# Per-image centroid clustering, exponentially weighted residual, 1x1 convolution, bias and ReLU

A Trainium2 kernel in raw Bass, and a series of changes to it. Each change is traced through the code, then its result is given.

Each of eight images is split into three units of 512 positions, and every engine runs its own instruction stream over the images: some unrolled, the rest in a `Fori` loop of two images per pass. While TensorE, VectorE, ScalarE and GpSimd finish image `b` (gather the cluster mean, subtract, scale by `alpha`, add `X`), the first three also prepare image `b + 1`: similarities, a first-maximum one-hot, cluster sums and averages. The convolution trails by `LAG` = 2 units and adds three products of high and low parts of `W` and `y` in the two `main` banks, from which ScalarE writes `OUT` and the sync engine stores it. `X`, `XS`, `Z`, `YH`, `YL`, `ohT` and `OUT` are double-buffered by parity. Semaphores order the work between engines, most with thresholds that `Step.times` computes from the image number.

## The reference

~~~python
import numpy as np
import jax
import jax.numpy as jnp
def _softmax(x, axis=-1):
    return jax.nn.softmax(x, axis=axis)
def _gelu(x):
    return jax.nn.gelu(x, approximate=True)
def _silu(x):
    return jax.nn.silu(x)
def _sigmoid(x):
    return jax.nn.sigmoid(x)
def _layernorm(x, axis=-1, eps=1e-05):
    m = jnp.mean(x, axis=axis, keepdims=True)
    v = jnp.var(x, axis=axis, keepdims=True)
    return (x - m) / jnp.sqrt(v + eps)
def _scatter_add(tgt, idx, src, axis=0):
    return tgt.at[idx].add(src)
def _segment_sum(src, seg, n):
    return jax.ops.segment_sum(src, seg, n)
kernel_name = 'mk_conv_seq_d1_conv_nchw1024_r2_447b41'
def setup_inputs(seed: int=0):
    np.random.seed(seed)
    _w = jnp.asarray
    def _rec_inputs():
        import jax
        import jax.numpy as jnp
        _gk = jax.random.key(seed)
        x = -4.65e-05 + 0.9999 * jax.random.normal(jax.random.fold_in(_gk, 1), (8, 512, 32, 48), jnp.float32)
        return x
    x = _rec_inputs()
    def _L0_conv_setup():
        import jax, jax.numpy as jnp
        import numpy as np
        EPS = 1e-12
        key = jax.random.key(seed)
        k1, k2, k3, k4 = jax.random.split(key, 4)
        B, C, H, W_sp = (8, 512, 32, 48)
        N = 40
        x = jax.random.normal(k1, (B, C, H, W_sp), dtype=jnp.float32)
        centroids = jax.random.normal(k2, (N, C), dtype=jnp.float32)
        W = jax.random.normal(k3, (C, C), dtype=jnp.float32) * 0.02
        b = jax.random.normal(k4, (C,), dtype=jnp.float32) * 0.02
        return {'x': x, 'centroids': centroids, 'W': W, 'b': b}
    _L0_conv_all = _L0_conv_setup()
    _L0_conv_in = {k: v for k, v in _L0_conv_all.items() if k in ('centroids', 'W', 'b')}
    del _L0_conv_all
    return {'x': x, 'L0_conv_centroids': _L0_conv_in['centroids'], 'L0_conv_W': _L0_conv_in['W'], 'L0_conv_b': _L0_conv_in['b']}
def reference(x, L0_conv_centroids, L0_conv_W, L0_conv_b):
    import jax
    import jax.numpy as jnp
    def _L0_conv_ref(x, centroids, W, b):
        import jax, jax.numpy as jnp
        import numpy as np
        EPS = 1e-12
        N = centroids.shape[0]
        B = x.shape[0]
        xn = x / jnp.maximum(jnp.linalg.norm(x, axis=1, keepdims=True), EPS)
        cn = centroids / jnp.maximum(jnp.linalg.norm(centroids, axis=1, keepdims=True), EPS)
        sim = jnp.einsum('bchw,nc->bnhw', xn, cn)
        idx = jnp.argmax(sim, axis=1)
        onehot = jax.nn.one_hot(idx, N, dtype=x.dtype)
        sum_x = jnp.einsum('bhwn,bchw->bnc', onehot, x)
        count = jnp.sum(onehot, axis=(1, 2))
        centroids_local = sum_x / jnp.maximum(count, 1.0)[..., None]
        gathered = centroids_local[jnp.arange(B)[:, None, None], idx]
        delta = jnp.transpose(gathered, (0, 3, 1, 2)) - x
        alpha = jnp.exp(-jnp.mean(delta * delta, axis=1, keepdims=True))
        y = x + alpha * delta
        out = jnp.einsum('oc,bchw->bohw', W, y) + b[None, :, None, None]
        return jax.nn.relu(out)
    def _gn(v, G=32, eps=1e-05):
        B_, C_, H_, W_ = v.shape
        g = v.reshape(B_, G, C_ // G, H_, W_)
        m = jnp.mean(g, axis=(2, 3, 4), keepdims=True)
        s = jnp.var(g, axis=(2, 3, 4), keepdims=True)
        return ((g - m) / jnp.sqrt(s + eps)).reshape(v.shape)
    def _ln_c(v, eps=1e-06):
        m = jnp.mean(v, axis=1, keepdims=True)
        s = jnp.var(v, axis=1, keepdims=True)
        return (v - m) / jnp.sqrt(s + eps)
    def _ln_t(v, eps=1e-05):
        m = jnp.mean(v, axis=-1, keepdims=True)
        s = jnp.var(v, axis=-1, keepdims=True)
        return (v - m) / jnp.sqrt(s + eps)
    def _to_tokens(v):
        B_, C_, H_, W_ = v.shape
        return v.reshape(B_, C_, H_ * W_).transpose(0, 2, 1)
    def _from_tokens(t, like):
        B_, C_, H_, W_ = like.shape
        return t.transpose(0, 2, 1).reshape(B_, C_, H_, W_)
    x = _L0_conv_ref(x, L0_conv_centroids, L0_conv_W, L0_conv_b)
    return x
_drawn_inputs = setup_inputs
def setup_inputs(seed=0):
    import zlib
    import numpy as np
    out = dict(_drawn_inputs(seed))
    spreads = {}
    factors = {}
    for name, (base, spread) in spreads.items():
        noise = np.random.default_rng([zlib.crc32(name.encode()), seed]).standard_normal(out[name].shape)
        drawn = base * np.exp(spread * noise) if base else spread * noise
        out[name] = jnp.asarray(drawn.astype(out[name].dtype))
    for name, factor in factors.items():
        out[name] = (out[name] * factor).astype(out[name].dtype)
    return out
~~~

## The kernel

This version passes the check below.

~~~python
from contextlib import ExitStack
import numpy as np
import concourse.bass as bass
from concourse import mybir
F32 = mybir.dt.float32
F32R = mybir.dt.float32r
BF16 = mybir.dt.bfloat16
ALU = mybir.AluOpType
ACT = mybir.ActivationFunctionType
AXIS_X = mybir.AxisListType.X
P = 128
BATCH, C, HW, N = 8, 512, 32 * 48, 40
KC = C // P
UNIT = 512
PARTS = HW // UNIT
UNITS = BATCH * PARTS
TILES = UNIT // P
Q = 4
QT = UNIT // Q
BLK = 32
NPAD = 64
HALF = TILES // 2
COPIES = 3
NK = COPIES * N
LAG = 2
EPS = 1e-12
class Step:
    def __init__(self, i, base):
        self.i, self.base = i, base
    def plus(self, n):
        return Step(self.i, self.base + n)
    def times(self, per, plus):
        fixed = per * self.base + plus
        return fixed if self.i is None else self.i * (2 * per) + fixed
def wait(eng, sem, value):
    if isinstance(value, int) and value <= 0:
        return
    eng.wait_ge(sem, value)
def build(nc, x, cent, w, bias, out):
    ctx = ExitStack()
    with ctx:
        def sb(name, shape, dt):
            return ctx.enter_context(nc.sbuf_tensor(name, shape, dt))
        def sem(name):
            return ctx.enter_context(nc.semaphore(name))
        X = [sb(f"x{j}", [P, KC, HW], F32) for j in range(2)]
        XS = [sb(f"xs{j}", [P, C // BLK, QT], F32) for j in range(2)]
        XT = sb("xt", [P, PARTS, TILES, C], F32)
        Z = [sb(f"z{j}", [P, KC, UNIT], F32) for j in range(2)]
        SQ = sb("sq", [P, KC, UNIT], F32)
        YH = [sb(f"yh{j}", [P, KC, UNIT], F32R) for j in range(2)]
        YL = [sb(f"yl{j}", [P, KC, UNIT], F32R) for j in range(2)]
        WH = sb("wh", [P, KC, C], F32R)
        WL = sb("wl", [P, KC, C], F32R)
        OUT = [sb(f"o{j}", [P, KC, UNIT], F32) for j in range(2)]
        alpha = sb("alpha", [P, UNIT], F32)
        simS = sb("sim_s", [P, PARTS, HALF, P], F32)
        oh = sb("oh", [P, PARTS * TILES, NPAD], F32)
        oh3 = sb("oh3", [P, PARTS * TILES, COPIES, N], BF16)
        ohT = [sb(f"oht{j}", [NK, HW], BF16) for j in range(2)]
        sums = sb("sums", [P, C], F32)
        avg = sb("avg", [NK, C], F32)
        rest = sb("rest", [NK, C], F32)
        part1 = sb("part1", [NK, C], BF16)
        part2 = sb("part2", [NK, C], BF16)
        G = sb("g", [NK, C], BF16)
        count = sb("count", [NK, 1], F32)
        count1 = sb("count1", [NK, 1], F32)
        rcount = sb("rcount", [NK, 1], F32)
        best = sb("best", [P, PARTS * TILES], F32)
        tie = sb("tie", [P, PARTS * TILES, N], BF16)
        rank = sb("rank", [P, PARTS * TILES, N], BF16)
        first = sb("first", [P, PARTS * TILES], BF16)
        cnT = sb("cn_t", [P, KC, NPAD], F32)
        bcol = sb("bcol", [P, KC], F32)
        ident = sb("ident", [P, P], F32)
        identb = sb("identb", [P, P], BF16)
        ones = sb("ones", [P, P], F32)
        select = sb("select", [P, COPIES, N], F32)
        weight = sb("weight", [P, N], BF16)
        below2 = sb("below2", [NK, 1], F32)
        below3 = sb("below3", [NK, 1], F32)
        cstat = sb("cstat", [NPAD, 8], F32)
        Wraw = OUT[0]
        craw = SQ[0:NPAD, 0, :]
        cnorm = SQ[0:NPAD, 1, :]
        csq = SQ[0:NPAD, 2, :]
        main = [ctx.enter_context(nc.psum_tensor(f"main{j}", [P, UNIT], F32)) for j in range(2)]
        gat = ctx.enter_context(nc.psum_tensor("gat", [P, 2, UNIT], F32))
        fa = ctx.enter_context(nc.psum_tensor("fa", [P, 2, UNIT], F32))
        fb = ctx.enter_context(nc.psum_tensor("fb", [P, 2, UNIT], F32))
        simP = [fa[:, 0, 0:256], fa[:, 1, 0:256], fa[:, 0, 256:512]]
        simT = fb[:, :, :].rearrange("p a (s h n) -> p (a s h) n", h=2, n=NPAD)
        ohP = fa[:, :, :].rearrange("p a n -> p (a n)").bitcast(BF16)
        sumP, copP = fb[:, 0, :], fb[0:NK, 1, :]
        x_in = [[sem(f"x_in{j}_{u}") for u in range(PARTS)] for j in range(2)]
        xs_in = [sem(f"xs_in{j}") for j in range(2)]
        w_in, c_in, b_in = sem("w_in"), sem("c_in"), sem("b_in")
        out_done = [sem(f"out_done{j}") for j in range(2)]
        const_done, ident_done = sem("const_done"), sem("ident_done")
        craw_done, cstat_done, cn_done, cnT_ps, cnT_done = (
            sem("craw_done"), sem("cstat_done"), sem("cn_done"), sem("cnt_ps"), sem("cnt_done"))
        wT_ps, wh_done, wl_done = sem("wt_ps"), sem("wh_done"), sem("wl_done")
        a_done, simS_done, simT_done = sem("a_done"), sem("sims_done"), sem("simt_done")
        arg_step, oh_done, oh3_done = sem("arg_step"), sem("oh_done"), sem("oh3_done")
        ohP_done, ohT_done = sem("ohp_done"), sem("oht_done")
        tr_done, c_done, sums_done, cop_done = sem("tr_done"), sem("c_done"), sem("sums_done"), sem("cop_done")
        avg_step, g_ready = sem("avg_step"), sem("g_ready")
        gat_done, z_done, sq_done, add_step, s_done = (
            sem("gat_done"), sem("z_done"), sem("sq_done"), sem("add_step"), sem("s_done"))
        one_done, exp_done, za_done, y_done = sem("one_done"), sem("exp_done"), sem("za_done"), sem("y_done")
        hi_done, lo_done, main_done, relu_done = (
            sem("hi_done"), sem("lo_done"), sem("main_done"), sem("relu_done"))
        x_rows = x.rearrange("b (k p) s -> b p k s", p=P)
        x_blocks = x.rearrange("b (m j) s -> b j m s", j=BLK)
        out_rows = out.rearrange("b (k p) s -> b p k s", p=P)
        block = ctx.enter_context(nc.Block())
        def wT(k):
            return (main[0][:, :], main[1][:, :], gat[:, 0, :], gat[:, 1, :])[k]
        def par(b, p=0):
            return (b.base + p) % 2
        def conv_unit(b, p):
            d, q = divmod(p - LAG, PARTS)
            bm = b.plus(d)
            return bm, q, bm.i is not None or 0 <= bm.base < BATCH
        def images(eng, body, lo=1, hi=BATCH - 1):
            for n in range(lo):
                body(Step(None, n))
            pairs = (hi - lo) // 2
            with eng.Fori(0, pairs) as i:
                body(Step(i, lo))
                body(Step(i, lo + 1))
            for n in range(lo + 2 * pairs, BATCH):
                body(Step(None, n))
        def index(b):
            return slice(b.base, b.base + 1) if b.i is None else bass.ds(b.times(1, 0), 1)
        @block.sync
        def _(sp):
            def load_x(b, u):
                wait(sp, y_done, b.times(PARTS, u + 1 - 2 * PARTS))
                sp.dma_start(X[par(b)][:, :, u * UNIT:(u + 1) * UNIT],
                             x_rows[index(b), :, :, u * UNIT:(u + 1) * UNIT].rearrange("b p k s -> (b p) k s")
                             ).then_inc(x_in[par(b)][u], 16)
            def load_xs(b, u):
                wait(sp, tr_done, b.times(PARTS, u - 1))
                for q in range(Q):
                    at = u * UNIT + q * QT
                    sp.dma_start(XS[par(b, u)][q * BLK:(q + 1) * BLK, :, :],
                                 x_blocks[index(b), :, :, at:at + QT].rearrange("b j m s -> (b j) m s")
                                 ).then_inc(xs_in[par(b, u)], 16)
            def store(b, p):
                bm, u, there = conv_unit(b, p)
                if not there:
                    return
                wait(sp, relu_done, b.times(KC * PARTS, KC * (p - LAG + 1)))
                sp.dma_start(out_rows[index(bm), :, :, u * UNIT:(u + 1) * UNIT].rearrange("b p k s -> (b p) k s"),
                             OUT[par(b, p - LAG)][:, :, :]).then_inc(out_done[par(b, p - LAG)], 16)
            def body(b):
                n1, n2 = b.plus(1), b.plus(2)
                has1 = b.i is not None or n1.base < BATCH
                has2 = b.i is not None or n2.base < BATCH
                store(b.plus(-1), PARTS - 1)
                if has1:
                    load_x(n1, 2)
                    load_xs(n1, 2)
                if has2:
                    load_xs(n2, 0)
                store(b, 0)
                if has2:
                    load_x(n2, 0)
                    load_xs(n2, 1)
                store(b, 1)
                if has2:
                    load_x(n2, 1)
            sp.dma_start(craw[0:N, :], cent).then_inc(c_in, 16)
            first_image = Step(None, 0)
            load_x(first_image, 0)
            sp.dma_start(Wraw[:, :, :], w.rearrange("(k p) c -> p k c", p=P)).then_inc(w_in, 16)
            load_x(first_image, 1)
            load_xs(first_image, 0)
            load_x(first_image, 2)
            load_xs(first_image, 1)
            with nc.allow_non_contiguous_dma(reason="512 bias values, once"):
                sp.dma_start(bcol[:, :], bias.rearrange("(k p) -> p k", p=P)).then_inc(b_in, 16)
            load_xs(first_image, 2)
            second = first_image.plus(1)
            load_x(second, 0)
            load_x(second, 1)
            load_xs(second, 0)
            load_xs(second, 1)
            images(sp, body, 1, BATCH - 2)
            end = Step(None, BATCH)
            store(end.plus(-1), PARTS - 1)
            store(end, 0)
            store(end, 1)
            for j in range(2):
                sp.wait_ge(out_done[j], 16 * (UNITS // 2))
        @block.gpsimd
        def _(pool):
            pool.memset(ident[:, :], 0.0).then_inc(ident_done, 1)
            pool.memset(ones[:, :], 1.0).then_inc(const_done, 1)
            pool.memset(select[:, :, :], 0.0).then_inc(ident_done, 1)
            pool.memset(below2[:, :], 0.0).then_inc(ident_done, 1)
            pool.memset(below3[:, :], 0.0).then_inc(ident_done, 1)
            pool.wait_ge(ident_done, 4)
            pool.affine_select(out=ident[:, :], in_=ident[:, :], compare_op=ALU.not_equal, fill=1.0,
                               base=0, pattern=[[-1, P]], channel_multiplier=1).then_inc(ident_done, 1)
            pool.affine_select(out=select[:, :, :], in_=select[:, :, :], compare_op=ALU.not_equal, fill=1.0,
                               base=0, pattern=[[0, COPIES], [-1, N]], channel_multiplier=1).then_inc(ident_done, 1)
            for m, rows in ((below2, N), (below3, 2 * N)):
                pool.affine_select(out=m[:, :], in_=m[:, :], compare_op=ALU.is_gt, fill=-1.0,
                                   base=rows, pattern=[[0, 1]], channel_multiplier=-1).then_inc(const_done, 1)
            pool.wait_ge(ident_done, 6)
            pool.affine_select(out=select[:, :, :], in_=select[:, :, :], compare_op=ALU.not_equal, fill=1.0,
                               base=-NPAD, pattern=[[0, COPIES], [-1, N]], channel_multiplier=1
                               ).then_inc(const_done, 1)
            pool.tensor_copy(identb[:, :], ident[:, :]).then_inc(const_done, 1)
            def y_add(b, p):
                wait(pool, za_done, b.times(PARTS, p + 1))
                z = Z[par(b, p)]
                pool.tensor_tensor(z[:, :, :], z[:, :, :], X[par(b)][:, :, p * UNIT:(p + 1) * UNIT],
                                   ALU.add).then_inc(y_done, 1)
            def body(b):
                for p in range(PARTS):
                    before, q = (b, p - 1) if p else (b.plus(-1), PARTS - 1)
                    if before.i is not None or before.base >= 0:
                        y_add(before, q)
                    wait(pool, sq_done, b.times(2 * PARTS, 2 * p + 2))
                    pool.tensor_tensor(SQ[:, 0:2, :], SQ[:, 0:2, :], SQ[:, 2:4, :], ALU.add).then_inc(add_step, 1)
                    wait(pool, add_step, b.times(PARTS, p + 1))
                    pool.tensor_tensor(SQ[:, 0, :], SQ[:, 0, :], SQ[:, 1, :], ALU.add).then_inc(s_done, 1)
            images(pool, body)
            y_add(Step(None, BATCH - 1), PARTS - 1)
        @block.vector
        def _(dve):
            v_ = nc.vector
            def transpose_unit(b, u):
                wait(dve, xs_in[par(b, u)], unit_loads(b, u))
                wait(dve, c_done, b.times(1, 0))
                v_.transpose(XT[:, u, :, :].rearrange("p t (m j) -> p m t j", j=BLK),
                             XS[par(b, u)][:, :, :]).then_inc(tr_done, 1)
            def unit_loads(b, u):
                fixed = 16 * Q * ((PARTS * b.base + u) // 2 + 1)
                return fixed if b.i is None else b.i * (16 * Q * PARTS) + fixed
            def argmax(b):
                shape = [P, PARTS * TILES, N]
                sims = simT[:, 0:PARTS * TILES, 0:N]
                steps = 4
                wait(dve, simT_done, b.times(1, 1))
                wait(dve, oh_done, b.times(1, 0))
                v_.tensor_reduce(best[:, :], sims, AXIS_X, ALU.max).then_inc(arg_step, 1)
                wait(dve, arg_step, b.times(steps, 1))
                v_.tensor_tensor(tie[:, :, :], sims, best[:, :].unsqueeze(2).to_broadcast(shape),
                                 ALU.is_ge).then_inc(arg_step, 1)
                wait(dve, arg_step, b.times(steps, 2))
                v_.tensor_tensor(rank[:, :, :], tie[:, :, :], weight[:, :].unsqueeze(1).to_broadcast(shape),
                                 ALU.mult).then_inc(arg_step, 1)
                wait(dve, arg_step, b.times(steps, 3))
                v_.tensor_reduce(first[:, :], rank[:, :, :], AXIS_X, ALU.max).then_inc(arg_step, 1)
                wait(dve, arg_step, b.times(steps, 4))
                wait(dve, c_done, b.times(1, 0))
                wait(dve, oh3_done, b.times(1, 0))
                v_.tensor_tensor(oh[:, :, 0:N], rank[:, :, :], first[:, :].unsqueeze(2).to_broadcast(shape),
                                 ALU.is_equal).then_inc(oh_done, 1)
            def averages(b):
                steps = 6
                wait(dve, ohT_done, b.times(1, 1))
                wait(dve, g_ready, b.times(1, 0))
                v_.tensor_scalar(count1[:, :], count[:, :], 1.0, None, ALU.max).then_inc(avg_step, 1)
                wait(dve, avg_step, b.times(steps, 1))
                v_.reciprocal(rcount[:, :], count1[:, :]).then_inc(avg_step, 1)
                wait(dve, avg_step, b.times(steps, 2))
                wait(dve, cop_done, b.times(1, 1))
                v_.tensor_scalar(avg[:, :], copP, rcount[:, :], None, ALU.mult).then_inc(avg_step, 1)
                wait(dve, avg_step, b.times(steps, 3))
                v_.tensor_copy(part1[:, :], avg[:, :]).then_inc(avg_step, 1)
                wait(dve, avg_step, b.times(steps, 4))
                v_.scalar_tensor_tensor(out=rest[:, :], in0=part1[:, :], scalar=below2[:, :], in1=avg[:, :],
                                        op0=ALU.mult, op1=ALU.add).then_inc(avg_step, 1)
                wait(dve, avg_step, b.times(steps, 5))
                v_.tensor_copy(part2[:, :], rest[:, :]).then_inc(avg_step, 1)
                wait(dve, avg_step, b.times(steps, 6))
                wait(dve, gat_done, b.times(KC * PARTS, 0))
                v_.scalar_tensor_tensor(out=G[:, :], in0=part2[:, :], scalar=below3[:, :], in1=rest[:, :],
                                        op0=ALU.mult, op1=ALU.add).then_inc(g_ready, 1)
            def delta(b, p, half):
                wait(dve, gat_done, b.times(KC * PARTS, KC * p + 2 * half + 2))
                wait(dve, hi_done, b.times(PARTS, p - 1))
                wait(dve, lo_done, b.times(PARTS, p - 1))
                k = slice(2 * half, 2 * half + 2)
                v_.tensor_tensor(Z[par(b, p)][:, k, :], gat[:, :, :], X[par(b)][:, k, p * UNIT:(p + 1) * UNIT],
                                 ALU.subtract).then_inc(z_done, 1)
            def scale_delta(b, p):
                z = Z[par(b, p)]
                wait(dve, exp_done, b.times(PARTS, p + 1))
                v_.tensor_tensor(z[:, :, :], z[:, :, :], alpha[:, :].unsqueeze(1).to_broadcast([P, KC, UNIT]),
                                 ALU.mult).then_inc(za_done, 1)
            def low(b, p):
                wait(dve, hi_done, b.times(PARTS, p + 1))
                wait(dve, main_done, b.times(KC * PARTS, KC * (p - 1)))
                j = par(b, p)
                v_.tensor_tensor(YL[j][:, :, :], Z[j][:, :, :], YH[j][:, :, :].bitcast(F32),
                                 ALU.subtract).then_inc(lo_done, 1)
            def body(b):
                nxt = b.plus(1)
                there = b.i is not None or nxt.base < BATCH
                for p in range(PARTS):
                    before, q = (b, p - 1) if p else (b.plus(-1), PARTS - 1)
                    delta(b, p, 0)
                    if there and p == 0:
                        transpose_unit(nxt, 0)
                    if there and p == 1:
                        transpose_unit(nxt, 2)
                    delta(b, p, 1)
                    if there and p == 0:
                        transpose_unit(nxt, 1)
                    if before.i is not None or before.base >= 0:
                        low(before, q)
                    if there and p == 1:
                        argmax(nxt)
                    if there and p == 2:
                        averages(nxt)
                    scale_delta(b, p)
            v_.memset(oh[:, :, :], 0.0).then_inc(const_done, 1)
            for n in range(N):
                last = v_.memset(weight[:, n:n + 1], float(NPAD - n))
            last.then_inc(const_done, 1)
            v_.memset(cnorm, 0.0).then_inc(craw_done, 1)
            dve.wait_ge(cstat_done, 2)
            s = lambda c: cstat[0:N, c:c + 1]
            v_.tensor_scalar(s(2), s(1), EPS, None, ALU.max).then_inc(cstat_done, 1)
            dve.wait_ge(cstat_done, 3)
            v_.reciprocal(s(3), s(2)).then_inc(cstat_done, 1)
            dve.wait_ge(cstat_done, 4)
            v_.scalar_tensor_tensor(out=s(4), in0=s(0), scalar=s(3), in1=s(2),
                                    op0=ALU.mult, op1=ALU.add).then_inc(cstat_done, 1)
            dve.wait_ge(cstat_done, 5)
            v_.tensor_scalar(s(5), s(4), 0.5, EPS, ALU.mult, ALU.max).then_inc(cstat_done, 1)
            dve.wait_ge(cstat_done, 6)
            v_.reciprocal(s(6), s(5)).then_inc(cstat_done, 1)
            dve.wait_ge(cstat_done, 7)
            dve.wait_ge(craw_done, 1)
            v_.tensor_scalar(cnorm[0:N, :], craw[0:N, :], s(6), None, ALU.mult).then_inc(cn_done, 1)
            transpose_unit(Step(None, 0), 0)
            for k in range(KC):
                dve.wait_ge(wh_done, k + 1)
                v_.tensor_tensor(WL[:, k, :], wT(k), WH[:, k, :].bitcast(F32), ALU.subtract).then_inc(wl_done, 1)
            transpose_unit(Step(None, 0), 1)
            transpose_unit(Step(None, 0), 2)
            dve.wait_ge(const_done, 7)
            argmax(Step(None, 0))
            averages(Step(None, 0))
            images(dve, body)
            low(Step(None, BATCH - 1), PARTS - 1)
        @block.scalar
        def _(act):
            a_ = nc.scalar
            def square(b, p, half):
                wait(act, z_done, b.times(2 * PARTS, 2 * p + half + 1))
                wait(act, one_done, b.times(PARTS, p))
                k = slice(2 * half, 2 * half + 2)
                a_.activation(SQ[:, k, :], Z[par(b, p)][:, k, :], ACT.Square).then_inc(sq_done, 1)
            def exp(b, p):
                wait(act, one_done, b.times(PARTS, p + 1))
                wait(act, za_done, b.times(PARTS, p))
                a_.activation(alpha[:, :], gat[:, 0, :], ACT.Exp, scale=-1.0 / C).then_inc(exp_done, 1)
            def high(b, p):
                wait(act, y_done, b.times(PARTS, p + 1))
                wait(act, main_done, b.times(KC * PARTS, KC * (p - 1)))
                a_.activation(YH[par(b, p)][:, :, :], Z[par(b, p)][:, :, :], ACT.Copy).then_inc(hi_done, 1)
            def relu(b, p, o):
                if not conv_unit(b, p)[2]:
                    return
                j = par(b, p - LAG)
                wait(act, main_done, b.times(KC * PARTS, KC * (p - LAG) + o + 1))
                if o == 0:
                    fixed = 16 * ((PARTS * b.base + p - LAG) // 2)
                    wait(act, out_done[j], fixed if b.i is None else b.i * (16 * PARTS) + fixed)
                a_.activation(OUT[j][:, o, :], main[o % 2][:, :], ACT.Relu, bias=bcol[:, o:o + 1]
                              ).then_inc(relu_done, 1)
            def copy_sims(b, u):
                wait(act, a_done, b.times(PARTS, u + 1))
                wait(act, simT_done, b.times(1, 0))
                a_.activation(simS[:, u, :, :].rearrange("p t (q i) -> p q t i", q=Q),
                              simP[u].rearrange("p (q t i) -> p q t i", q=Q, t=HALF), ACT.Copy
                              ).then_inc(simS_done, 1)
            def copy_onehot(b):
                wait(act, oh_done, b.times(1, 1))
                wait(act, ohP_done, b.times(1, 0))
                a_.activation(oh3[:, :, :, :], oh[:, :, 0:N].unsqueeze(2).to_broadcast(
                    [P, PARTS * TILES, COPIES, N]), ACT.Copy).then_inc(oh3_done, 1)
            def evacuate_onehot(b):
                wait(act, ohP_done, b.times(1, 1))
                wait(act, g_ready, b.times(1, 0))
                wait(act, gat_done, b.times(KC * PARTS, -KC * PARTS))
                a_.activation(ohT[par(b)][:, :], ohP[0:NK, 0:HW], ACT.Copy, accum_out=count[:, :]
                              ).then_inc(ohT_done, 1)
            def copy_sums(b):
                wait(act, c_done, b.times(1, 1))
                wait(act, cop_done, b.times(1, 0))
                a_.activation(sums[:, :], sumP, ACT.Copy).then_inc(sums_done, 1)
            def body(b):
                nxt = b.plus(1)
                there = b.i is not None or nxt.base < BATCH
                for p in range(PARTS):
                    before, q = (b, p - 1) if p else (b.plus(-1), PARTS - 1)
                    if before.i is not None or before.base >= 0:
                        relu(before, q, 3)
                    square(b, p, 0)
                    if there and p == 1:
                        copy_sims(nxt, 2)
                    relu(b, p, 0)
                    square(b, p, 1)
                    if there and p == 0:
                        copy_sims(nxt, 0)
                    if there and p == 2:
                        evacuate_onehot(nxt)
                    if before.i is not None or before.base >= 0:
                        high(before, q)
                    relu(b, p, 1)
                    if there and p == 0:
                        copy_sims(nxt, 1)
                    if there and p == 2:
                        copy_sums(nxt)
                    relu(b, p, 2)
                    exp(b, p)
                    if there and p == 1:
                        copy_onehot(nxt)
            act.wait_ge(c_in, 16)
            a_.activation(csq[0:N, :], craw[0:N, :], ACT.Square, accum_out=cstat[0:N, 0:1]).then_inc(cstat_done, 1)
            act.wait_ge(cstat_done, 1)
            a_.activation(cstat[0:N, 1:2], cstat[0:N, 0:1], ACT.Sqrt).then_inc(cstat_done, 1)
            act.wait_ge(cnT_ps, 1)
            a_.activation(cnT[:, :, :], fb[:, 0, 0:KC * NPAD].rearrange("p (k n) -> p k n", k=KC),
                          ACT.Copy).then_inc(cnT_done, 1)
            for k in range(KC):
                act.wait_ge(wT_ps, k + 1)
                a_.activation(WH[:, k, :], wT(k), ACT.Copy).then_inc(wh_done, 1)
            act.wait_ge(b_in, 16)
            b0 = Step(None, 0)
            for u in range(PARTS):
                copy_sims(b0, u)
            copy_onehot(b0)
            evacuate_onehot(b0)
            copy_sums(b0)
            images(act, body)
            end = Step(None, BATCH)
            relu(end.plus(-1), PARTS - 1, 3)
            relu(end, 0, 0)
            high(end.plus(-1), PARTS - 1)
            for o in (1, 2, 3):
                relu(end, 0, o)
            for o in range(KC):
                relu(end, 1, o)
        @block.tensor
        def _(pe):
            t_ = nc.tensor
            def similarities(b, u):
                loaded = 16 * (b.base // 2 + 1)
                wait(pe, x_in[par(b)][u], loaded if b.i is None else b.i * 16 + loaded)
                wait(pe, ohT_done, b.times(1, 0))
                if u == 2:
                    wait(pe, simS_done, b.times(PARTS, 1))
                rows = X[par(b)]
                for k in range(KC):
                    for h in range(2):
                        toks = rows[:, k, u * UNIT:(u + 1) * UNIT].rearrange("p (q s) -> p q s", q=Q)
                        last = t_.matmul(simP[u][NPAD * h:NPAD * (h + 1), :], cnT[:, k, :],
                                         toks[:, :, h * HALF * BLK:(h + 1) * HALF * BLK],
                                         start=(k == 0), stop=(k == KC - 1))
                last.then_inc(a_done, 1)
            def transpose_sims(b):
                wait(pe, simS_done, b.times(PARTS, PARTS))
                wait(pe, g_ready, b.times(1, 0))
                for u in range(PARTS):
                    for t in range(HALF):
                        s = u * HALF + t
                        last = t_.transpose(fb[:, s // 4, (s % 4) * P:(s % 4 + 1) * P], simS[:, u, t, :], ident[:, :])
                last.then_inc(simT_done, 1)
            def slot(u, t):
                return (u * HALF + t % HALF) * 2 + t // HALF
            def transpose_onehot(b):
                wait(pe, oh3_done, b.times(1, 1))
                wait(pe, simS_done, b.times(PARTS, PARTS))
                for u in range(PARTS):
                    for t in range(TILES):
                        dst = ohP[0:NK, u * UNIT:(u + 1) * UNIT].rearrange("n (q t i) -> n q t i", q=Q, t=TILES)
                        last = t_.transpose(dst[:, :, t, :], oh3[:, slot(u, t), :, :].rearrange("p r n -> p (r n)"),
                                            identb[:, :])
                last.then_inc(ohP_done, 1)
            def sum_clusters(b, units):
                if units[0] == 0:
                    wait(pe, oh_done, b.times(1, 1))
                wait(pe, tr_done, b.times(PARTS, units[-1] + 1))
                for u in units:
                    for t in range(HALF):
                        for h in range(2):
                            tile = HALF * h + t
                            last = t_.matmul(sumP[NPAD * h:NPAD * (h + 1), :], oh[:, slot(u, tile), :],
                                             XT[:, u, tile, :], start=(u == 0 and t == 0),
                                             stop=(u == PARTS - 1 and t == HALF - 1))
                if units[-1] == PARTS - 1:
                    last.then_inc(c_done, 1)
            def add_halves(b):
                wait(pe, sums_done, b.times(1, 1))
                t_.matmul(copP, select[:, :, :].rearrange("p r n -> p (r n)"), sums[:, :],
                          start=True, stop=True).then_inc(cop_done, 1)
            def gather(b, p, half):
                wait(pe, g_ready, b.times(1, 1))
                wait(pe, ohT_done, b.times(1, 1))
                if half == 0:
                    wait(pe, exp_done, b.times(PARTS, p))
                    wait(pe, z_done, b.times(2 * PARTS, 2 * p))
                else:
                    wait(pe, z_done, b.times(2 * PARTS, 2 * p + 1))
                for j in range(2):
                    k = 2 * half + j
                    t_.matmul(gat[:, j, :], G[:, k * P:(k + 1) * P], ohT[par(b)][:, p * UNIT:(p + 1) * UNIT],
                              start=True, stop=True).then_inc(gat_done, 1)
            def sum_squares(b, p):
                wait(pe, z_done, b.times(2 * PARTS, 2 * p + 2))
                wait(pe, s_done, b.times(PARTS, p + 1))
                t_.matmul(gat[:, 0, :], ones[:, :], SQ[:, 0, :], start=True, stop=True).then_inc(one_done, 1)
            def convolve(b, p, o):
                if not conv_unit(b, p)[2]:
                    return
                j = par(b, p - LAG)
                if o == 0:
                    wait(pe, hi_done, b.times(PARTS, p - LAG + 1))
                    wait(pe, lo_done, b.times(PARTS, p - LAG + 1))
                wait(pe, relu_done, b.times(KC * PARTS, KC * (p - LAG) + o - 1))
                cols = slice(o * P, (o + 1) * P)
                for k in range(KC):
                    t_.matmul(main[o % 2][:, :], WH[:, k, cols], YH[j][:, k, :], start=(k == 0), stop=False)
                    t_.matmul(main[o % 2][:, :], WH[:, k, cols], YL[j][:, k, :], start=False, stop=False)
                    last = t_.matmul(main[o % 2][:, :], WL[:, k, cols], YH[j][:, k, :], start=False,
                                     stop=(k == KC - 1))
                last.then_inc(main_done, 1)
            def body(b):
                nxt = b.plus(1)
                there = b.i is not None or nxt.base < BATCH
                for p in range(PARTS):
                    gather(b, p, 0)
                    if there and p == 0:
                        similarities(nxt, 0)
                    if there and p == 1:
                        similarities(nxt, 2)
                    if there and p == 2:
                        transpose_onehot(nxt)
                        sum_clusters(nxt, [0])
                    convolve(b, p, 0)
                    gather(b, p, 1)
                    if there and p == 0:
                        similarities(nxt, 1)
                    if there and p == 2:
                        sum_clusters(nxt, [1, 2])
                    convolve(b, p, 1)
                    if there and p == 1:
                        transpose_sims(nxt)
                    convolve(b, p, 2)
                    if there and p == 2:
                        add_halves(nxt)
                    sum_squares(b, p)
                    convolve(b, p, 3)
            pe.wait_ge(const_done, 7)
            pe.wait_ge(ident_done, 6)
            pe.wait_ge(cn_done, 1)
            for k in range(KC):
                last = t_.transpose(fb[:, 0, k * NPAD:(k + 1) * NPAD], cnorm[:, k * P:(k + 1) * P],
                                    ident[0:NPAD, 0:NPAD])
            last.then_inc(cnT_ps, 1)
            pe.wait_ge(w_in, 16)
            for k in range(KC):
                for o in range(KC):
                    last = t_.transpose(wT(k)[:, o * P:(o + 1) * P], Wraw[:, o, k * P:(k + 1) * P], ident[:, :])
                last.then_inc(wT_ps, 1)
            b0 = Step(None, 0)
            pe.wait_ge(cnT_done, 1)
            for u in range(PARTS):
                similarities(b0, u)
            transpose_sims(b0)
            transpose_onehot(b0)
            sum_clusters(b0, [0, 1, 2])
            add_halves(b0)
            pe.wait_ge(wl_done, KC)
            images(pe, body)
            end = Step(None, BATCH)
            for p in range(LAG):
                for o in range(KC):
                    convolve(end, p, o)
def kernel(x, L0_conv_centroids, L0_conv_W, L0_conv_b):
    import concourse.bacc as bacc
    from concourse.bass_utils import run_bass_kernel_spmd
    nc = bacc.Bacc("TRN2", target_bir_lowering=False, num_devices=1)
    x = np.asarray(x)
    shape = x.shape
    arrays = {
        "x": np.ascontiguousarray(x).reshape(BATCH, C, HW),
        "centroids": np.ascontiguousarray(L0_conv_centroids),
        "w": np.ascontiguousarray(L0_conv_W),
        "bias": np.ascontiguousarray(L0_conv_b),
    }
    args = [nc.dram_tensor(n, a.shape, F32, kind="ExternalInput").ap() for n, a in arrays.items()]
    out = nc.dram_tensor("out", (BATCH, C, HW), F32, kind="ExternalOutput").ap()
    build(nc, *args, out)
    got = run_bass_kernel_spmd(nc, [arrays], core_ids=[0])
    return got.results[0]["out"].reshape(shape)
~~~

## The check

Each version is built for the chip and then run in the instruction-level simulator with its race detector on. The run must end, and the outputs must be finite and agree with the reference within bounds. A version can fail by a data race (a PSUM bank conflict among them), a semaphore race, a deadlock, NaN or inf, wrong values, a read of memory that it has not written, or a refusal by the build. The simulator fills memory that was never written with NaN and refuses most reads of bytes that still belong to an earlier tile.

## Change 1, to the kernel above

~~~diff
--- before.py
+++ after.py
@@ -540,7 +540,10 @@
                 nxt = b.plus(1)
                 there = b.i is not None or nxt.base < BATCH
                 for p in range(PARTS):
+                    alone = not conv_unit(b, p)[2]
                     gather(b, p, 0)
+                    if alone:
+                        gather(b, p, 1)
                     if there and p == 0:
                         similarities(nxt, 0)
                     if there and p == 1:
@@ -549,7 +552,8 @@
                         transpose_onehot(nxt)
                         sum_clusters(nxt, [0])
                     convolve(b, p, 0)
-                    gather(b, p, 1)
+                    if not alone:
+                        gather(b, p, 1)
                     if there and p == 0:
                         similarities(nxt, 1)
                     if there and p == 2:
@@ -569,11 +573,6 @@
                 last = t_.transpose(fb[:, 0, k * NPAD:(k + 1) * NPAD], cnorm[:, k * P:(k + 1) * P],
                                     ident[0:NPAD, 0:NPAD])
             last.then_inc(cnT_ps, 1)
-            pe.wait_ge(w_in, 16)
-            for k in range(KC):
-                for o in range(KC):
-                    last = t_.transpose(wT(k)[:, o * P:(o + 1) * P], Wraw[:, o, k * P:(k + 1) * P], ident[:, :])
-                last.then_inc(wT_ps, 1)
             b0 = Step(None, 0)
             pe.wait_ge(cnT_done, 1)
             for u in range(PARTS):
@@ -581,6 +580,11 @@
             transpose_sims(b0)
             transpose_onehot(b0)
             sum_clusters(b0, [0, 1, 2])
+            pe.wait_ge(w_in, 16)
+            for k in range(KC):
+                for o in range(KC):
+                    last = t_.transpose(wT(k)[:, o * P:(o + 1) * P], Wraw[:, o, k * P:(k + 1) * P], ident[:, :])
+                last.then_inc(wT_ps, 1)
             add_halves(b0)
             pe.wait_ge(wl_done, KC)
             images(pe, body)
~~~

On TensorE, the change issues `gather(b, p, 1)` right after `gather(b, p, 0)` where no convolution is due, and moves the `Wraw` transposes behind `sum_clusters(b0, [0, 1, 2])`. Two things are to be checked: whether the early second `gather` has its `gat` banks free when it writes them, and whether every wait TensorE meets before raising `wT_ps` is satisfied by instructions placed ahead of the waits on `wT_ps` and `wh_done`.

`conv_unit(b, p)` has no convolution only for image 0 at `p` 0 and 1, where the image it names is -1. There `gather(b, p, 1)` still waits for `z_done` of `2p + 1`, which `delta(b, p, 0)` raises after reading both banks of `gat`. That `delta` needs the two `gat_done` increments of `gather(b, p, 0)`, queued just ahead, and its `hi_done` and `lo_done` thresholds are not above 0. The banks are free when the early `gather` writes them.

TensorE's way to `wT_ps` now leads through `similarities(b0, 2)`. Units 0 and 2 share a bank of `fa`, so `wait(pe, simS_done, b.times(PARTS, 1))` waits for 1. Only `copy_sims` on ScalarE raises `simS_done`, and four `WH` copies stand ahead of `copy_sims(b0, 0)` in ScalarE's FIFO queue. The first has `act.wait_ge(wT_ps, k + 1)`, a wait for 1.

TensorE therefore waits with `simS_done` at 0 for ScalarE, and ScalarE waits with `wT_ps` at 0 for transposes queued behind TensorE's wait. VectorE stands at `wh_done` of 1. The circle is closed and no engine can move.

Verdict: it deadlocks.

Result: the version deadlocked.

~~~text
DeadlockException: Deadlock detected!
simulate(): machine quiescent with 58 timeline(s) still parked — deadlock:
  core 0 I-1006: parked on SemWait { wait: SyncWait { sync_type: semaphore, id: 120, ant_name: Some("wt_ps"), wait_mode: sem_ge_imm, wait_value: Some(1), wait_reg: None }, receive_overhead_ns: 8 }
  core 0 I-1008: parked on DeviceAcquire { device: Engine { engine: Activation, component: WAIT_STAGE }, role: OTHER, parts: DeviceParts { mask: 65535, mode: 0 } }
  core 0 I-1010: parked on DeviceAcquire { device: Engine { engine: Activation, component: WAIT_STAGE }, role: OTHER, parts: DeviceParts { mask: 65535, mode: 0 } }
  core 0 I-1012: parked on DeviceAcquire { device: Engine { engine: Activation, component: WAIT_STAGE }, role: OTHER, parts: DeviceParts { mask: 65535, mode: 0 } }
[cut]
~~~

## Change 2, to the kernel above

~~~diff
--- before.py
+++ after.py
@@ -159,7 +159,6 @@
                 n1, n2 = b.plus(1), b.plus(2)
                 has1 = b.i is not None or n1.base < BATCH
                 has2 = b.i is not None or n2.base < BATCH
-                store(b.plus(-1), PARTS - 1)
                 if has1:
                     load_x(n1, 2)
                     load_xs(n1, 2)
@@ -172,6 +171,7 @@
                 store(b, 1)
                 if has2:
                     load_x(n2, 1)
+                store(b, 2)
             sp.dma_start(craw[0:N, :], cent).then_inc(c_in, 16)
             first_image = Step(None, 0)
             load_x(first_image, 0)
@@ -247,7 +247,6 @@
                 sims = simT[:, 0:PARTS * TILES, 0:N]
                 steps = 4
                 wait(dve, simT_done, b.times(1, 1))
-                wait(dve, oh_done, b.times(1, 0))
                 v_.tensor_reduce(best[:, :], sims, AXIS_X, ALU.max).then_inc(arg_step, 1)
                 wait(dve, arg_step, b.times(steps, 1))
                 v_.tensor_tensor(tie[:, :, :], sims, best[:, :].unsqueeze(2).to_broadcast(shape),
@@ -265,7 +264,6 @@
             def averages(b):
                 steps = 6
                 wait(dve, ohT_done, b.times(1, 1))
-                wait(dve, g_ready, b.times(1, 0))
                 v_.tensor_scalar(count1[:, :], count[:, :], 1.0, None, ALU.max).then_inc(avg_step, 1)
                 wait(dve, avg_step, b.times(steps, 1))
                 v_.reciprocal(rcount[:, :], count1[:, :]).then_inc(avg_step, 1)
@@ -286,7 +284,6 @@
             def delta(b, p, half):
                 wait(dve, gat_done, b.times(KC * PARTS, KC * p + 2 * half + 2))
                 wait(dve, hi_done, b.times(PARTS, p - 1))
-                wait(dve, lo_done, b.times(PARTS, p - 1))
                 k = slice(2 * half, 2 * half + 2)
                 v_.tensor_tensor(Z[par(b, p)][:, k, :], gat[:, :, :], X[par(b)][:, k, p * UNIT:(p + 1) * UNIT],
                                  ALU.subtract).then_inc(z_done, 1)
~~~

The change moves the store of each image's first unit to the end of the sync `body`, leaves the tail's stores alone, and drops the `oh_done`, `g_ready` and `lo_done` waits in `argmax`, `averages` and `delta`. Two things are to be checked: whether `out_done` covers every store reading `OUT[1]` before `relu` rewrites it, and whether `delta` writes `Z` only after `low` has read it.

`store(b, 2)` now sends unit 0 of every image, 7 included, and the tail's `store(end.plus(-1), PARTS - 1)` sends image 7's unit 0 again. Numbered `3b + u` it is unit 21, out of `OUT[1]`. `relu` for unit 23 awaits `out_done[1]` of 16 × 11 = 176: ten stores of units 1 to 19 and one of unit 21. The second copy is not covered, but that fault lies in image 7.

`low(0, 2)` is issued in image 1 at `p` 0 and reads `Z[0]`. Only `scale_delta(1, 0)` stands between it and `delta(1, 1, 0)`, which writes `Z[0]`. Its `hi_done` wait for 3 names `high(0, 2)`, which `low` itself awaits. `gat_done` and `exp_done` lead back to `z_done` of 8, from `delta(1, 0, 1)`, issued before `low`. The convolutions ahead of `gather(1, 1, 0)` await `lo_done` of 2, which `low(0, 1)` gives.

No semaphore orders this write of `Z[0]` behind that read, and it comes six images before the doubled store. Being a write after a read on one FIFO engine, it breaks the check's rule.

Verdict: it fails with a data race.

Result: the version failed with a data race.

~~~text
RaceCondition: Single-core race (core 0)
WRITE(z0) without proper synchronization with prior op READ(z0) which is DVE instruction #98, but this WRITE is only synchronized with DVE instructions through #96.
Prior Instruction I-721 : DVE TensorTensor wait:S[main_done]>=R[DVE_tmp_718] out=[dt.float32r@yl0_set:[[2048, 128], [1, 2048]]] in=[dt.float32@z0_set:[[2048, 128], [1, 2048]], dt.float32@yh0_set:[[2048, 128], [1, 2048]]] op=AluOpType.subtract  update:S[lo_done]++1
Current Instruction I-730 : DVE TensorTensor wait:S[hi_done]>=R[DVE_tmp_715] out=[dt.float32@z0_set:[[2048, 128], [1, 1024]]] in=[dt.float32@gat_set:[[1024, 128], [1, 1024]], dt.float32@x1_set+512:[[6144, 128], [1536, 2], [1, 512]]] op=AluOpType.subtract  update:S[z_done]++1
~~~

## Change 3, to the kernel above

~~~diff
--- before.py
+++ after.py
@@ -159,7 +159,6 @@
                 n1, n2 = b.plus(1), b.plus(2)
                 has1 = b.i is not None or n1.base < BATCH
                 has2 = b.i is not None or n2.base < BATCH
-                store(b.plus(-1), PARTS - 1)
                 if has1:
                     load_x(n1, 2)
                     load_xs(n1, 2)
@@ -172,6 +171,7 @@
                 store(b, 1)
                 if has2:
                     load_x(n2, 1)
+                store(b, 2)
             sp.dma_start(craw[0:N, :], cent).then_inc(c_in, 16)
             first_image = Step(None, 0)
             load_x(first_image, 0)
@@ -190,7 +190,6 @@
             load_xs(second, 1)
             images(sp, body, 1, BATCH - 2)
             end = Step(None, BATCH)
-            store(end.plus(-1), PARTS - 1)
             store(end, 0)
             store(end, 1)
             for j in range(2):
@@ -247,7 +246,6 @@
                 sims = simT[:, 0:PARTS * TILES, 0:N]
                 steps = 4
                 wait(dve, simT_done, b.times(1, 1))
-                wait(dve, oh_done, b.times(1, 0))
                 v_.tensor_reduce(best[:, :], sims, AXIS_X, ALU.max).then_inc(arg_step, 1)
                 wait(dve, arg_step, b.times(steps, 1))
                 v_.tensor_tensor(tie[:, :, :], sims, best[:, :].unsqueeze(2).to_broadcast(shape),
@@ -265,7 +263,6 @@
             def averages(b):
                 steps = 6
                 wait(dve, ohT_done, b.times(1, 1))
-                wait(dve, g_ready, b.times(1, 0))
                 v_.tensor_scalar(count1[:, :], count[:, :], 1.0, None, ALU.max).then_inc(avg_step, 1)
                 wait(dve, avg_step, b.times(steps, 1))
                 v_.reciprocal(rcount[:, :], count1[:, :]).then_inc(avg_step, 1)
~~~

The change moves the store of each image's first unit from the start of the next sync `body` to the end of its own, deletes the matching tail store, and drops one wait each in `argmax` and `averages`. Two things are to be checked: whether each unit of `OUT` is stored exactly once, and whether `simT_done` and `ohT_done` order `argmax` and `averages` behind the previous image's reads of their buffers.

`store(b, 2)` has `d` = 0 and `u` = 0, so each of the eight bodies sends unit 0 of its own image. `store(b, 0)` and `store(b, 1)` send units 1 and 2 of image `b - 1`, and the tail's two calls with `end` send those of image 7. That is 24 stores, 12 per `OUT` buffer, matching `16 * (UNITS // 2)`. The end of one body adjoins the start of the next, so each store keeps its place among the loads, and its wait is still `relu_done` of `12b + 4`.

`argmax(b)` waits for `simT_done` of `b + 1`, and `transpose_sims(b)` first waited for `g_ready` of `b`. That is the last instruction of `averages(b - 1)`, which began after `ohT_done` of `b`. `evacuate_onehot`, `transpose_onehot` and `copy_onehot` carry this back through `ohP_done` and `oh3_done` to `oh_done` of `b`, so the last reads of `rank` and `first` are over.

`averages(b)` waits for `ohT_done` of `b + 1`, and `evacuate_onehot(b)` itself waits for `g_ready` of `b`. The previous averages have therefore ended. Both remaining waits imply the dropped ones.

Verdict: it passes the check.

Result: the version passed the check.
